# A change to a kernel

A Trainium2 kernel in raw Bass. Each change is traced through the code before it is run; then its result is given, and at the end why.

## The inputs

From the reference program:

~~~python
kernel_name = 'mk_lm_tower_d1_tok_ids1024_r4_3b31d1'
~~~

The reference program's inputs, by name, type and shape:

~~~text
x: int32 [8, 512]
L0_tok_W: float32 [50257, 256]
L0_attn_WQ_w: float32 [256, 256]
L0_attn_WQ_b: float32 [256]
L0_attn_WK_w: float32 [256, 256]
L0_attn_WK_b: float32 [256]
L0_attn_WV_w: float32 [256, 256]
L0_attn_WV_b: float32 [256]
L0_attn_Wo_w: float32 [256, 256]
L0_attn_Wo_b: float32 [256]
L0_ffn_router_w: float32 [256, 8]
L0_ffn_w1: float32 [8, 256, 256]
L0_ffn_w2: float32 [8, 256, 256]
L0_ffn_shared_gate_up: float32 [256, 512]
L0_ffn_shared_down: float32 [256, 256]
L0_ffn_shared_gate_w: float32 [256, 1]
~~~

## The kernel

This version passes the check below. Parts that the changes do not touch are left out, as marked.

~~~python
from contextlib import ExitStack
import concourse.bass as bass
from concourse import mybir
F32 = mybir.dt.float32
F32R = mybir.dt.float32r
BF16 = mybir.dt.bfloat16
I32 = mybir.dt.int32
U32 = mybir.dt.uint32
ALU = mybir.AluOpType
ACT = mybir.ActivationFunctionType
AX = mybir.AxisListType
P = 128
NB, T, D = 8, 512, 256
H, DK = 16, 16
E, F = 8, 256
TB, DC = T // P, D // P
HH = 4
HG = H // HH
CH = E + 1
STEPS = 12
LOOP_FIRST = 2
HALF = DK // 2
TERMS_Q = (0, 0, 1, 0, 2, 1)
TERMS_K = (0, 1, 0, 2, 0, 1)
NT = len(TERMS_Q)
KS = NT * DK
KM = KS + 3
STORES = 16 * TB // 2
LOADS = 2 * NT * 16
EPS = 1e-5
NEG = -3.0e38
SCALE = 1.0 / DK ** 0.5
MAX_FILLS = ((3,), (2,), (0, 1))
NF = HH * len(MAX_FILLS)
ROUND_KEYS = ((0,), (1,), (2, 3))
NR = len(ROUND_KEYS)
MOE_LAST = 4 * CH + 1
def max_fills(i):
    if i >= 8:
        return []
    return [3 * (i // 2) + 2] if i % 2 else [3 * (i // 2), 3 * (i // 2) + 1]
def moe_step(s, i):
    return (-2, STEPS * 3 + i - 3) if s == 0 else (-1, STEPS * (s - 1) + i - 3)
# ... lines 44 to 71 left out
    def __init__(self, t, fixed=None):
        self.t = t
        n = t if fixed is None else fixed
        self.n = n
        self.early = 0 <= n + 2 < NB
        self.nxt = 0 <= n + 1 < NB
        self.att = 0 <= n < NB
        self.epi = 0 <= n - 1 < NB
        self.tail = 0 <= n - 2 < NB
        self.has = {2: self.early, 1: self.nxt, 0: self.att, -1: self.epi, -2: self.tail}
    def count(self, per, d, k):
        if isinstance(self.t, int):
            return min(max((self.t + d) * per + k, 0), NB * per)
        assert (LOOP_FIRST + d) * per + k > 0
        return self.t * per + (d * per + k)
    def held(self, eng, per, d, k):
        value = self.count(per, d, k)
        return value if isinstance(value, int) else eng.snap(eng.to_reg(value))
def lm_block_kernel(nc, x, table, pe, cos, sin2, wqkv, bqkv, wo, bo, wr, w1, w2, wgu, wdn, out, loop):
    ctx = ExitStack()
    with ctx:
        def sb(name, shape, dt=F32):
            return ctx.enter_context(nc.sbuf_tensor(name, shape, dt))
        def bank(name, n=1):
            return ctx.enter_context(nc.psum_tensor(name, [P, n, 512], F32))
        def sem(name):
            return ctx.enter_context(nc.semaphore(name))
        parts_dram = nc.dram_tensor("qk_parts", (3, 4, P, T), BF16, kind="Internal").ap()
        base_dram = nc.dram_tensor("pe_plus_bias", (T, D), F32, kind="Internal").ap()
        ident = sb("ident", [P, P])
        identb = sb("identb", [P, P], BF16)
        causal = sb("causal", [P, T], BF16)
        cos_sb = sb("cos_sb", [P, TB, HALF])
        sin_sb = sb("sin_sb", [P, TB, DK])
        bias = sb("bias", [P, 3 * D])
        spread = sb("spread", [P, CH, P], BF16)
        iota8 = sb("iota8", [P, E])
        minus_half = sb("minus_half", [P, TB])
# ... lines 110 to 118 left out
        res = sb("res", [P, TB, D])
        h1 = sb("h1", [P, TB, D])
        o_tok = sb("o_tok", [P, TB, D])
        v_new = sb("v_new", [P, TB, D])
        v_aug = sb("v_aug", [P, TB, H, DK + 1])
# ... lines 124 to 134 left out
        k_terms = sb("k_terms", [P, HG, HH, T], BF16)
# ... lines 136 to 157 left out
        cw_parts = sb("cw_parts", [P, TB, P], BF16)
# ... lines 159 to 162 left out
        bank_fg = bank("bank_fg", 2)
        bank_y = bank("bank_y", 2)
        go = sem("go")
        s_ld = sem("s_ld"); s_cd = sem("s_cd"); s_cp = sem("s_cp"); s_cv = sem("s_cv"); s_cq = sem("s_cq")
        s_wd = [sem("s_wd0"), sem("s_wd1")]
        s_we = [sem("s_we0"), sem("s_we1")]
        s_wh = sem("s_wh"); s_wl = sem("s_wl"); s_ea = sem("s_ea"); s_base = sem("s_base")
        s_tab = sem("s_tab"); s_idx = sem("s_idx"); s_gat = sem("s_gat")
        s_tabr = sem("s_tabr"); s_idxr = sem("s_idxr"); s_gatr = sem("s_gatr")
# ... lines 172 to 188 left out
        READ = {"plain": (s_mr, HG * NF), "router": (s_lg, 3), "heads": (s_on, HG), "weights": (s_ce, 1),
                "spread": (s_cb, CH), "maxima": (s_me, HG)}
        USES = ring_uses()
        def ring_bank(use):
            return USES.index(use) % 2
# ... lines 194 to 207 left out
        def rounds(eng, body):
            for n in range(-2, LOOP_FIRST):
                body(Round(n))
            if loop:
                with eng.Fori(LOOP_FIRST, NB - 2) as t:
                    body(Round(t, fixed=3))
            else:
                for n in range(LOOP_FIRST, NB - 2):
                    body(Round(n))
            for n in range(NB - 2, NB + 2):
                body(Round(n))
        def seq(ap, r, d):
            if isinstance(r.t, int):
                return ap[r.t + d:r.t + d + 1]
            return ap[bass.ds(r.t + d, 1)]
        def weight_pieces():
            cut = []
            def rows(w):
                return w.rearrange("(c p) n -> p c n", p=P)
            for c in range(DC):
                cut.append((rows(wqkv)[:, c, 0:512], wqkv_h[:, c, 0:512], wqkv_l[:, c, 0:512], 512))
            cut.append((rows(wqkv)[:, :, 512:768], wqkv_h[:, :, 512:768], wqkv_l[:, :, 512:768], 512))
            cut.append((rows(wo), wo_h[:], wo_l[:], 512))
            cut.append((rows(wr), wr_h[:], wr_l[:], DC * (E + 2)))
            for c in range(DC):
                cut.append((rows(wgu)[:, c, :], wgu_h[:, c, :], wgu_l[:, c, :], 512))
            cut.append((rows(wdn), wdn_h[:], wdn_l[:], 512))
            for e in range(E):
                cut.append((rows(w1[e]), w1_h[:, :, e, :], w1_l[:, :, e, :], 512))
                cut.append((rows(w2[e]), w2_h[:, :, e, :], w2_l[:, :, e, :], 512))
            return cut
        def stage(n, width):
            flat = h1[:].rearrange("p k d -> p (k d)")[:, 512 * (n % 2):512 * (n % 2) + width]
            return flat if width == 512 and weight_shape(n) == 1 else flat.rearrange("p (c n) -> p c n", c=DC)
        def weight_shape(n):
            return 1 if len(weight_pieces()[n][1].shape) == 2 else 2
        block = ctx.enter_context(nc.Block())
        @block.sync
        def _(sp):
            sp.dma_start(cos_sb[:], cos.rearrange("(k p) c -> p k c", p=P)).then_inc(s_ld, 16)
            sp.dma_start(sin_sb[:], sin2.rearrange("(k p) c -> p k c", p=P)).then_inc(s_ld, 16)
            sp.dma_start(bias[:], bqkv.rearrange("(a n) -> a n", a=1).broadcast_to([P, 3 * D])).then_inc(s_ld, 16)
            sp.dma_start(res[:], pe.rearrange("(k p) d -> p k d", p=P)).then_inc(s_cd, 16)
            sp.dma_start(v_new[:, 0, :], bo.rearrange("(a n) -> a n", a=1).broadcast_to([P, D])).then_inc(s_cd, 16)
            pieces = weight_pieces()
            for n, (src, _, _, width) in enumerate(pieces[:FIRST_PIECES]):
                if n >= 2:
                    sp.wait_ge(s_wl, n - 1)
                sp.dma_start(stage(n, width), src).then_inc(s_wd[n % 2], 16)
            sp.wait_ge(s_base, 1)
            sp.dma_start(base_dram.rearrange("(k p) d -> p k d", p=P), res[:]).then_inc(s_cd, 16)
            sp.wait_ge(s_cd, 48)
            def body(r):
                if r.att:
                    load_terms(r, 0, 3)
                if r.tail:
                    sp.wait_ge(s_fin, r.count(2, -2, 2))
                    sp.dma_start(seq(out, r, -2).rearrange("a (k p) d -> p (a k) d", p=P), o_tok[:]).then_inc(s_out, 16)
                if r.att:
                    load_maxima(r, 0, 1)
                if r.nxt:
                    for k in range(TB):
                        sp.wait_ge(s_pl, r.count(TB, 1, k + 1))
                        sp.wait_ge(s_pm, r.count(TB, 1, k + 1))
                        sp.wait_ge(s_ph, r.count(TB, 1, k + 1))
                        sp.wait_ge(s_terms[3], r.count(LOADS, 0, LOADS))
                        cols = slice((k % 2) * P, (k % 2 + 1) * P)
                        sp.dma_start(parts_dram[:, :, :, k * P:(k + 1) * P].rearrange("a c p t -> p (a c) t"),
                                     parts[:, :, :, cols].rearrange("p a c t -> p (a c) t")).then_inc(s_pw[k % 2], 16)
                    load_terms(r, 1, 0)
                if r.att:
                    load_maxima(r, 0, 2)
                if r.nxt:
                    load_terms(r, 1, 1)
                if r.early:
                    x_read, x2_read, divided = r.held(sp, 1, 2, 0), r.held(sp, 1, -1, 1), r.held(sp, TB, 2, 0)
                    sp.wait_ge(s_xt, x_read)
                    sp.wait_ge(s_x2t, x2_read)
                    sp.wait_ge(s_pl, divided)
                    sp.dma_start(h_in[:], pe.rearrange("(k p) d -> p k d", p=P)).then_inc(s_tab, 16)
                    sp.wait_ge(s_gat, r.count(64, 2, 0))
                    sp.dma_start(idx[:], seq(x, r, 2).rearrange("a p k -> (a p) k")).then_inc(s_idx, 16)
                if r.att:
                    sp.wait_ge(s_h1, r.count(2, 0, 0))
                    sp.dma_start(res[:], base_dram.rearrange("(k p) d -> p k d", p=P)).then_inc(s_tabr, 16)
                    sp.wait_ge(s_gatr, r.count(64, 0, 0))
                    sp.dma_start(idx_res[:], seq(x, r, 0).rearrange("a p k -> (a p) k")).then_inc(s_idxr, 16)
                    load_maxima(r, 0, 3)
                if r.nxt:
                    load_terms(r, 1, 2)
                    load_maxima(r, 1, 0)
            def load_maxima(r, d, g):
                turned, scored = r.held(sp, HG, d, g + 1), r.held(sp, HG * STEPS, d - 1, STEPS * (g + 1))
                sp.wait_ge(s_me, turned)
                sp.wait_ge(s_sf, scored)
                for a in range(3):
                    sp.dma_start(q_terms[KS + a:KS + a + 1, g, :, :], max_rows[HH * a:HH * (a + 1), :]).then_inc(s_mrow[g], 16)
            def load_terms(r, d, g):
                stored, scored = r.held(sp, STORES, d, STORES), r.held(sp, HG * STEPS, d - 1, STEPS * (g + 1))
                sp.wait_ge(s_pw[0], stored)
                sp.wait_ge(s_pw[1], stored)
                sp.wait_ge(s_sf, scored)
                rows = slice((g % 2) * 64, (g % 2) * 64 + 64)
                for j in range(NT):
                    for c, terms, dst in ((0, TERMS_Q, q_terms), (2, TERMS_K, k_terms)):
                        sp.dma_start(dst[DK * j:DK * (j + 1), g, :, :],
                                     parts_dram[terms[j], c + g // 2, rows, :].rearrange("(h i) t -> i h t", i=DK))\
                            .then_inc(s_terms[g], 16)
# ... lines 316 to 318 left out
        def _(pe_eng):
            t_eng = pe_eng
            def product(dst, lh, ll, rh, rl, first, last):
                t_eng.matmul(dst, lh, rh, start=first, stop=False, skip_group_check=True)
                t_eng.matmul(dst, lh, rl, start=False, stop=False, skip_group_check=True)
                return t_eng.matmul(dst, ll, rh, start=False, stop=last, skip_group_check=True)
            def plain_scores(r, d, g, f):
                head = f // len(MAX_FILLS)
                use = ("plain", d, NF * g + f)
                t_eng.wait_ge(s_terms[g], r.count(LOADS, d, LOADS))
                t_eng.wait_ge(*ring_free(r, use))
                off = 0
                for qb in MAX_FILLS[f % len(MAX_FILLS)]:
                    last = t_eng.matmul(ring[:, ring_bank(use), off:off + (qb + 1) * P], q_terms[0:KS, g, head, qb * P:(qb + 1) * P],
                                        k_terms[0:KS, g, head, 0:(qb + 1) * P], start=True, stop=True)
                    off += (qb + 1) * P
                last.then_inc(s_mf, 1)
            def scores(r, g, i):
                t_eng.wait_ge(s_mrow[g], r.count(48, 0, 48))
                t_eng.wait_ge(s_exp, r.count(HG * STEPS, 0, STEPS * g + i))
                off = 0
                for kb in ROUND_KEYS[i // HH]:
                    n = T - kb * P
                    last = t_eng.matmul(bank_s[:, 0, off:off + n], k_terms[0:KM, g, i % HH, kb * P:(kb + 1) * P],
                                        q_terms[0:KM, g, i % HH, kb * P:T], start=True, stop=True)
                    off += n
                last.then_inc(s_sf, 1)
            def probs_v(r, d, g, rd):
                t_eng.wait_ge(s_mask, r.count(HG * STEPS, d, STEPS * g + HH * rd + HH))
                t_eng.wait_ge(s_exp, r.count(HG * STEPS, d, STEPS * g + HH * rd + HH))
                t_eng.wait_ge(s_v, r.count(1, d, 1))
# ... lines 350 to 361 left out
            def turn(dst, src, last_sem):
                for c in range(DC):
                    for k in range(TB):
                        last = t_eng.transpose(dst[:, c, k * P:(k + 1) * P], src[:, k, c * P:(c + 1) * P], ident[:])
                last.then_inc(last_sem, 1)
# ... lines 367 to 396 left out
            def experts(r, d, m, part):
                c, k = m // 4, m % 4
                half = k // 2
                if part == 1 and m == 2:
                    spread_weights(r, d, 0)
                if k % 2 == 0 and c < CH:
                    i = 2 * c + half
                    if part == 0:
                        free = i if c == 0 or (c == 1 and half == 0) else i - 1
                        t_eng.wait_ge(s_gx, r.count(2 * CH, d, free))
                    if part == 0 and i == 0:
                        t_eng.wait_ge(s_x2h, r.count(2, d, 2))
                        t_eng.wait_ge(s_x2l, r.count(2, d, 2))
                        t_eng.wait_ge(s_qk, r.count(TB, d + 2, TB))
                        t_eng.wait_ge(s_vn, r.count(TB, d + 2, TB))
                        t_eng.wait_ge(s_h1, r.count(2, d, 2))
                        if r.n <= 1:
                            t_eng.wait_ge(s_wl, len(weight_pieces()))
                    cols = slice(half * P, half * P + P)
                    dc = part
                    if c == 0:
                        product(bank_fg[:, 0, :], wgu_h[:, dc, cols], wgu_l[:, dc, cols], x2_h[:, dc, :], x2_l[:, dc, :],
                                dc == 0, dc == DC - 1)
                        up = slice(F + half * P, F + half * P + P)
                        last = product(bank_fg[:, 1, :], wgu_h[:, dc, up], wgu_l[:, dc, up], x2_h[:, dc, :], x2_l[:, dc, :],
                                       dc == 0, dc == DC - 1)
                    else:
                        last = product(bank_fg[:, half, :], w1_h[:, dc, c - 1, cols], w1_l[:, dc, c - 1, cols],
                                       x2_h[:, dc, :], x2_l[:, dc, :], dc == 0, dc == DC - 1)
                    if part == 1:
                        last.then_inc(s_up, 1)
                if k % 2 == 1:
                    cc, half = (c - 1, 1) if k == 1 else (c, 0)
                    if 0 <= cc < CH:
                        i = 2 * cc + half
                        if part == 0:
                            t_eng.wait_ge(s_gl, r.count(2 * CH, d, i + 1))
                        if part == 0 and i == 0:
                            t_eng.wait_ge(s_pc, r.count(TB, d + 2, TB))
                            t_eng.wait_ge(s_ph, r.count(TB, d + 2, TB))
                        dd = part
                        cols = slice(dd * P, dd * P + P)
                        wh, wl = (wdn_h[:, half, cols], wdn_l[:, half, cols]) if cc == 0 else \
                                 (w2_h[:, half, cc - 1, cols], w2_l[:, half, cc - 1, cols])
                        last = product(bank_y[:, dd, :], wh, wl, a_h[:, half, :], a_l[:, half, :], i == 0, i == 2 * CH - 1)
                        if part == 1:
                            last.then_inc(s_dn, 1)
                if part == 1 and k == 3 and c + 1 < CH:
                    spread_weights(r, d, c + 1)
            def spread_weights(r, d, c):
                t_eng.wait_ge(s_ce, r.count(1, d, 1))
                t_eng.wait_ge(*ring_free(r, ("spread", d, c)))
                t_eng.matmul(ring[:, ring_bank(("spread", d, c)), :], spread[:, (c + CH - 1) % CH, :], cw_rows[:], start=True, stop=True)\
                    .then_inc(s_sp, 1)
            def body(r):
                for s in range(4):
                    for i in range(STEPS):
                        d, m = moe_step(s, i)
                        plain_d = 1 if s == 3 else 0
# ... lines 456 to 502 left out
                        if s == 0 and i == 7 and r.epi:
                            t_eng.wait_ge(s_oh, r.count(2, -1, 2))
                            t_eng.wait_ge(s_ol, r.count(2, -1, 2))
                            if r.n <= 1:
                                t_eng.wait_ge(s_wl, 4)
                            for k in range(TB):
                                for c in range(DC):
# ... lines 510 to 535 left out
                        if s == 1 and i == 1 and r.epi:
                            t_eng.wait_ge(s_x2h, r.count(2, -1, 2))
                            t_eng.wait_ge(s_x2l, r.count(2, -1, 2))
                            if r.n <= 1:
                                t_eng.wait_ge(s_wl, 5)
                            t_eng.wait_ge(*ring_free(r, ("router", -1, 0)))
                            for k in range(TB):
# ... lines 543 to 547 left out
                        if s == 1 and i == 4 and r.epi:
# ... lines 549 to 553 left out
                            last.then_inc(s_ct, 1)
            t_eng.wait_ge(go, 1)
            rounds(t_eng, body)
        @block.scalar
        def _(act):
            def split_weight(n):
                _, hi, _, width = weight_pieces()[n]
                if n < FIRST_PIECES:
                    act.wait_ge(s_wd[n % 2], 16 * (n // 2 + 1))
                else:
                    act.wait_ge(s_we[n % 2], 16 * ((n - FIRST_PIECES) // 2 + 1))
                nc.scalar.activation(hi, stage(n, width), ACT.Copy).then_inc(s_wh, 1)
            for n in range(FIRST_PIECES):
                split_weight(n)
            def experts(r, d, m):
                c, k = m // 4, m % 4
                i = 2 * c + k // 2
                if k % 2 == 1 and c < CH:
                    act.wait_ge(s_up, r.count(2 * CH, d, i + 1))
                    act.wait_ge(s_gl, r.count(2 * CH, d, i - 1))
                    if i < 2:
                        act.wait_ge(s_gl, r.count(2 * CH, d - 1, 2 * CH))
                    if i < 2:
                        act.wait_ge(s_rot, r.count(TB, d + 2, TB))
                    if i < 2:
                        act.wait_ge(s_yt, r.count(1, d - 1, 1))
                    nc.scalar.activation(hid[:, k // 2, :], bank_fg[:, 0 if c == 0 else k // 2, :], ACT.Tanh, scale=0.5)\
                        .then_inc(s_th, 1)
            def experts_high(r, d, m):
                c, k = m // 4, m % 4
                cc, half = (c, 0) if k == 2 else (c - 1, 1)
                if k % 2 == 0 and 0 <= cc < CH:
                    i = 2 * cc + half
                    act.wait_ge(s_g, r.count(2 * CH, d, i + 1))
                    act.wait_ge(s_dn, r.count(2 * CH, d, i - 1))
                    if i < 2:
                        act.wait_ge(s_qkv, r.count(TB, d + 2, TB))
                    if i < 2:
                        act.wait_ge(s_op, r.count(2, d, 2))
                    nc.scalar.activation(a_h[:, half, :], hid[:, half, :], ACT.Copy).then_inc(s_gh, 1)
            def weights_out(r, d, c):
                act.wait_ge(s_sp, r.count(CH, d, c + 1))
                if c >= 2:
                    act.wait_ge(s_g, r.count(2 * CH, d, 2 * (c - 1)))
                if c < 2:
                    act.wait_ge(s_qt, r.count(TB, d + 2, TB))
                if c < 2:
                    act.wait_ge(s_g, r.count(2 * CH, d - 1, 2 * CH))
                nc.scalar.activation(cb[:, c % 2, :], ring[:, ring_bank(("spread", d, c)), :], ACT.Copy).then_inc(s_cb, 1)
            def high(src, dst, sem_out):
                for c in range(DC):
                    nc.scalar.activation(dst[:, c, :], src[:, c, :], ACT.Copy).then_inc(sem_out, 1)
            def values(r, k):
                act.wait_ge(s_qkv, r.count(TB, 1, k + 1))
                act.wait_ge(s_v, r.count(1, 1, 0))
                if r.n < 0:
                    act.wait_ge(s_base, 1)
                nc.scalar.activation(v_new[:, k, :], bank_fg[:, 1, 0:D], ACT.Copy).then_inc(s_vn, 1)
            def body(r):
                for s in range(4):
                    for i in range(STEPS):
# ... lines 615 to 701 left out
                            act.wait_ge(s_pw[k % 2], r.count(STORES, 1, 16 * (k // 2)))
                            nc.scalar.activation(parts[:, 0, :, cols], turned.rearrange("p (c t) -> p c t", c=4),
                                                 ACT.Copy).then_inc(s_ph, 1)
                        n = FIRST_PIECES + STEPS * (s - 1) + i
                        if r.n == 0 and FIRST_PIECES <= n + 1 < len(weight_pieces()):
                            src, _, _, width = weight_pieces()[n + 1]
                            act.wait_ge(s_wl, n)
                            act.dma_start(stage(n + 1, width), src).then_inc(s_we[(n + 1) % 2], 16)
                        if r.n == 0 and FIRST_PIECES <= n < len(weight_pieces()):
                            split_weight(n)
            act.wait_ge(go, 1)
            rounds(act, body)
        @block.vector
        def _(dve):
            v = nc.vector
            v.memset(causal[:], 0.0).then_inc(s_cv, 1)
            v.memset(v_aug[:], 1.0).then_inc(s_cv, 1)
            v.memset(cw_parts[:], 0.0).then_inc(s_cv, 1)
            v.memset(bank_o[:, 0, :], 0.0).then_inc(s_cv, 1)
            v.memset(k_terms[KS:P, :, :, :].rearrange("p g h t -> p (g h t)"), 1.0).then_inc(s_cv, 1)
            dve.wait_ge(s_cp, 6)
            v.tensor_copy(identb[:], ident[:]).then_inc(s_cv, 1)
            dve.wait_ge(s_cv, 6)
            dve.wait_ge(s_ld, 48)
            v.memset(minus_half[:], -0.5).then_inc(go, 1)
            dve.wait_ge(s_cd, 32)
            v.tensor_tensor(res[:], res[:], v_new[:, 0:1, :].broadcast_to([P, TB, D]), ALU.add).then_inc(s_base, 1)
            def low_weight(n):
                _, hi, lo, width = weight_pieces()[n]
                dve.wait_ge(s_wh, n + 1)
                v.tensor_tensor(lo, stage(n, width), hi.bitcast(F32), ALU.subtract).then_inc(s_wl, 1)
            for n in range(FIRST_PIECES):
                low_weight(n)
            def row_statistics(src, ks):
                for k in ks:
                    last = v.bn_stats(stats[:, k, :], src[:, k, :])
                return last
            def variances(r, d, chain):
                summed = r.held(dve, N_OPS, d, 1)
                dve.wait_ge(go, 1)
                dve.wait_ge(chain, summed)
                for k in range(TB):
                    last = v.bn_aggr(mv[:, k, :], stats[:, k, :])
                last.then_inc(chain, 1)
                dve.wait_ge(chain, r.count(N_OPS, d, 2))
                v.tensor_scalar(var_eps[:], mv[:, :, 1], EPS, None, ALU.add).then_inc(chain, 1)
            def normalise(src, chain):
                for k in range(TB):
                    last = v.tensor_scalar(h_in[:, k, :], src[:, k, :], mv[:, k, 0:1], rstd[:, k:k + 1], ALU.subtract, ALU.mult)
                last.then_inc(chain, 1)
            def low(r, d, src, hi, lo, filled, sem_out):
                for c in range(DC):
                    dve.wait_ge(filled, r.count(2, d, c + 1))
                    v.tensor_tensor(lo[:, c, :], src[:, c, :], hi[:, c, :].bitcast(F32), ALU.subtract).then_inc(sem_out, 1)
            def maxima(r, d, g, f):
                filled = r.held(dve, HG * NF, d, NF * g + f + 1)
                dve.wait_ge(go, 1)
                dve.wait_ge(s_mf, filled)
                b, off = ring_bank(("plain", d, NF * g + f)), 0
                for qb in MAX_FILLS[f % len(MAX_FILLS)]:
                    n = (qb + 1) * P
                    last = v.tensor_tensor_reduce(ring[:, b, off:off + n], ring[:, b, off:off + n], causal[:, T - n:T], 1.0, NEG,
                                                  ALU.add, ALU.max, row_max[:, qb, f // len(MAX_FILLS):f // len(MAX_FILLS) + 1])
                    off += n
                last.then_inc(s_mr, 1)
            def experts(r, d, m):
                c, k = m // 4, m % 4
                if k % 2 == 1 and c < CH:
                    half, i = k // 2, 2 * c + k // 2
                    dve.wait_ge(s_th, r.count(2 * CH, d, i + 1))
                    op = v.scalar_tensor_tensor(out=hid[:, half, :], in0=hid[:, half, :], scalar=1.0,
                                                in1=bank_fg[:, 0 if c == 0 else half, :], op0=ALU.add, op1=ALU.mult)
                    if c == 0:
                        op.then_inc(s_gs, 1)
                        dve.wait_ge(s_gs, r.count(2, d, half + 1))
                        op = v.tensor_tensor(hid[:, half, :], hid[:, half, :], bank_fg[:, 1, :], ALU.mult)
                    op.then_inc(s_gx, 1)
                    if i > 0:
                        weigh(r, d, i)
                if m == 2:
                    weigh(r, d, 0)
                cc, half = (c, 0) if k == 2 else (c - 1, 1)
                if k % 2 == 0 and 0 <= cc < CH:
                    i = 2 * cc + half
                    dve.wait_ge(s_gh, r.count(2 * CH, d, i + 1))
                    v.tensor_tensor(a_l[:, half, :], hid[:, half, :], a_h[:, half, :].bitcast(F32), ALU.subtract).then_inc(s_gl, 1)
            def weigh(r, d, i):
                dve.wait_ge(s_gx, r.count(2 * CH, d, i + 1))
                dve.wait_ge(s_cb, r.count(CH, d, i // 2 + 1))
                v.tensor_tensor(hid[:, i % 2, :], hid[:, i % 2, :], cb[:, i // 2 % 2, :], ALU.mult).then_inc(s_g, 1)
            def shift_logits(r):
                lg = ring[:, ring_bank(("router", -1, 0)), 0:TB * (E + 2)].rearrange("p (k e) -> p k e", k=TB)
                dve.wait_ge(s_rt, r.count(1, -1, 1))
                v.tensor_reduce(nmax[:], lg[:, :, 0:E], AX.X, ALU.max).then_inc(s_lg, 1)
                dve.wait_ge(s_lg, r.count(3, -1, 1))
                dve.wait_ge(s_ex, r.count(1, -2, 1))
                v.tensor_tensor(logit[:, :, 0:E], lg[:, :, 0:E], nmax[:, :].unsqueeze(2).broadcast_to([P, TB, E]), ALU.subtract)\
                    .then_inc(s_lg, 1)
                v.tensor_scalar(logit[:, :, E:CH], lg[:, :, E:CH], -1.0, None, ALU.mult).then_inc(s_lg, 1)
            def route(r, part):
                done = [0 if part == 0 else CW_FIRST]
                def link(op):
                    done[0] += 1
                    op.then_inc(s_cw, 1)
                def linked():
                    dve.wait_ge(s_cw, r.count(CW_OPS, -1, done[0]))
                def linked_alone():
                    so_far = r.held(dve, CW_OPS, -1, done[0])
                    dve.wait_ge(go, 1)
                    dve.wait_ge(s_cw, so_far)
                if part == 0:
# ... lines 813 to 841 left out
                link(v.scalar_tensor_tensor(out=cw[:, :, 0:E], in0=pick[:], scalar=0.5, in1=pr[:], op0=ALU.mult, op1=ALU.mult))
                linked()
                dve.wait_ge(s_ct, r.count(1, -2, 1))
                link(v.tensor_copy(cw_parts[:, :, 0:CH], cw[:]))
                linked()
                link(v.tensor_tensor(cw_rest[:], cw[:], cw_parts[:, :, 0:CH], ALU.subtract))
                linked()
# ... lines 849 to 852 left out
            def body(r):
                for s in range(4):
                    for i in range(STEPS):
# ... lines 856 to 892 left out
                        if i == 3 and r.has[hd]:
# ... lines 894 to 897 left out
                            dve.wait_ge(s_ott, r.count(1, hd, 0))
                            if s == 1:
                                dve.wait_ge(s_out, r.count(16, -2, 16))
                            v.tensor_tensor(o_tok[:, :, hg * HH * DK:(hg + 1) * HH * DK].rearrange("p k (h w) -> p k h w", h=HH),
                                            ht[:, :, :, 0:DK], rec[:].unsqueeze(3).broadcast_to([P, TB, HH, DK]), ALU.mult)\
                                .then_inc(s_on, 1)
                        if s == 3 and i == 8 and r.early:
# ... lines 905 to 910 left out
                        if s == 0 and i == 7 and r.epi:
                            dve.wait_ge(s_gatr, r.count(64, -1, 64))
                            if r.n <= 1:
                                dve.wait_ge(s_wl, len(weight_pieces()))
                            for half in range(2):
                                ks = slice(2 * half, 2 * half + 2)
                                dve.wait_ge(s_op, r.count(2, -1, half + 1))
                                dve.wait_ge(s_fin, r.count(2, -2, half + 1))
                                v.tensor_tensor(h1[:, ks, :], bank_fg[:, half, :].rearrange("p (k d) -> p k d", k=2),
                                                res[:, ks, :], ALU.add).then_inc(s_h1, 1)
                                dve.wait_ge(s_h1, r.count(2, -1, half + 1))
                                last = row_statistics(h1, (2 * half, 2 * half + 1))
# ... lines 923 to 931 left out
                            low(r, -1, bank_y, x2_h, x2_l, s_x2h, s_x2l)
                        if s == 0 and i == 10 and r.nxt:
                            biased(r, 0)
                        if r.n == 0 and s >= 1:
                            n = FIRST_PIECES + STEPS * (s - 1) + i
                            if n < len(weight_pieces()):
                                low_weight(n)
            def biased(r, k):
                dve.wait_ge(s_qkv, r.count(TB, 1, k + 1))
                dve.wait_ge(s_yt, r.count(1, -2, 1))
                dve.wait_ge(s_rot, r.count(TB, 1, k))
                dve.wait_ge(s_gl, r.count(2 * CH, -2, 2 * CH))
                v.tensor_tensor(hid[:, 0, :], bank_fg[:, 0, :], bias[:, 0:2 * D], ALU.add).then_inc(s_qk, 1)
                dve.wait_ge(s_qk, r.count(TB, 1, k + 1))
                x = hid[:, 0, :].rearrange("p (h a w) -> p h a w", a=2, w=HALF)
                y = hid[:, 1, :].rearrange("p (h a w) -> p h a w", a=2, w=HALF)
                for a in range(2):
                    sn = sin_sb[:, k:k + 1, a * HALF:(a + 1) * HALF].broadcast_to([P, 2 * H, HALF])
                    op = v.tensor_tensor(y[:, :, a, :], x[:, :, 1 - a, :], sn, ALU.mult)
                op.then_inc(s_rs, 1)
            def rotated(r, k):
                dve.wait_ge(s_rs, r.count(TB, 1, k + 1))
                dve.wait_ge(s_rc, r.count(TB, 1, k + 1))
                v.tensor_tensor(cb[:, 0, :], cb[:, 0, :], hid[:, 1, :], ALU.add).then_inc(s_rot, 1)
            rounds(dve, body)
        @block.gpsimd
        def _(pool):
            g = nc.gpsimd
            g.memset(ident[:], 0.0).then_inc(s_cq, 1)
            g.memset(spread[:], 0.0).then_inc(s_cq, 1)
            pool.wait_ge(s_cq, 2)
            g.affine_select(out=ident[:], in_=ident[:], compare_op=ALU.not_equal, fill=1.0, base=0,
                            pattern=[[-1, P]], channel_multiplier=1).then_inc(s_cp, 1)
            for a in range(3):
                g.affine_select(out=spread[:], in_=spread[:], compare_op=ALU.not_equal, fill=1.0, base=-CH * a,
                                pattern=[[-1, CH], [0, P]], channel_multiplier=1).then_inc(s_cp, 1)
                pool.wait_ge(s_cp, a + 2)
            g.iota(iota8[:], pattern=[[1, E]], base=0, channel_multiplier=0,
                   allow_small_or_imprecise_dtypes=True).then_inc(s_cp, 1)
            pool.wait_ge(s_cv, 1)
            last = causal[:, T - P:T]
            g.affine_select(out=last, in_=last, compare_op=ALU.is_ge, fill=NEG, base=0,
                            pattern=[[-1, P]], channel_multiplier=1).then_inc(s_cp, 1)
            pool.wait_ge(go, 1)
            def gather(r, d, dst, tab, ids, row_ids, done):
                here = r.held(pool, 16, d, 16)
                pool.wait_ge(go, 1)
                pool.wait_ge(tab, here)
                pool.wait_ge(ids, here)
                for k in range(TB):
                    g.indirect_dma_start(out=dst[:, k, :], out_offset=None, in_=table,
                                         in_offset=bass.IndirectOffsetOnAxis(ap=row_ids[:, k:k + 1], axis=0),
                                         compute_op=ALU.add).then_inc(done, 16)
            def power(r, d, chain, pooled):
                pool.wait_ge(chain, r.count(N_OPS, d, 3))
                g.tensor_tensor(rstd[:], var_eps[:], minus_half[:], ALU.pow).then_inc(pooled, 1)
            def body(r):
                for s in range(4):
                    for i in range(STEPS):
                        d, m = moe_step(s, i)
                        if s == 0 and i == 1 and r.att:
                            projected, used = r.held(pool, TB, 0, TB), r.held(pool, HG * NR, 0, 0)
                            pool.wait_ge(go, 1)
                            pool.wait_ge(s_vn, projected)
                            pool.wait_ge(s_pv, used)
                            v_bias = bias[:, 2 * D:3 * D].rearrange("p (h w) -> p h w", h=H).unsqueeze(1)
                            g.tensor_tensor(v_aug[:, :, :, 0:DK], v_new[:].rearrange("p k (h w) -> p k h w", h=H),
                                            v_bias.broadcast_to([P, TB, H, DK]), ALU.add).then_inc(s_v, 1)
                        if s == 0 and i == 6 and r.tail:
                            pool.wait_ge(s_yo, r.count(1, -2, 1))
                            pool.wait_ge(s_h1, r.count(2, -2, 2))
                            for half in range(2):
                                ks = slice(2 * half, 2 * half + 2)
                                g.tensor_tensor(o_tok[:, ks, :], o_tok[:, ks, :], h1[:, ks, :], ALU.add).then_inc(s_fin, 1)
                        if s == 2 and i == 8 and r.early:
                            gather(r, 2, h_in, s_tab, s_idx, idx, s_gat)
                        if r.att:
                            rd, head = i // HH, i % HH
                            buf = probs1 if rd == 1 else probs0
                            written = r.held(pool, HG * STEPS, 0, STEPS * s + i + 1)
                            pool.wait_ge(go, 1)
                            pool.wait_ge(s_exp, written)
                            if rd == 2:
                                blk = buf[:, head, 0:T].rearrange("p (a c) -> p a c", a=2)[:, :, 0:P]
# ... lines 1016 to 1019 left out
                            g.affine_select(out=blk, in_=blk, compare_op=ALU.is_ge, fill=0.0, base=0,
                                            pattern=pattern, channel_multiplier=-1).then_inc(s_mask, 1)
                        if s == 3 and i == 8 and r.early:
                            power(r, 2, s_n1, s_n1p)
                        if s == 0 and i == 7 and r.epi:
                            power(r, -1, s_n2, s_n2p)
                        if s == 1 and 1 <= i <= TB and r.nxt:
                            k = i - 1
                            cols = slice((k % 2) * P, (k % 2 + 1) * P)
                            pool.wait_ge(s_pm, r.count(TB, 1, k + 1))
                            g.tensor_tensor(parts[:, 2, :, cols], split[:, k % 2, :].rearrange("p (c t) -> p c t", c=4),
                                            parts[:, 1, :, cols], ALU.subtract).then_inc(s_pl, 1)
                        k = {(0, 11): 0, (1, 0): 1, (1, 1): 2, (1, 2): 3}.get((s, i))
                        if k is not None and r.nxt:
                            pool.wait_ge(s_qk, r.count(TB, 1, k + 1))
                            pool.wait_ge(s_qt, r.count(TB, 1, k))
                            pool.wait_ge(s_g, r.count(2 * CH, -2, 2 * CH))
                            g.tensor_tensor(cb[:, 0, :].rearrange("p (h w) -> p h w", w=HALF),
                                            hid[:, 0, :].rearrange("p (h w) -> p h w", w=HALF),
                                            cos_sb[:, k:k + 1, :].broadcast_to([P, 4 * H, HALF]), ALU.mult).then_inc(s_rc, 1)
                        if s == 1 and i < TB and r.nxt:
                            k = i
                            cols = slice((k % 2) * P, (k % 2 + 1) * P)
                            rest = split[:, k % 2, :].rearrange("p (c t) -> p c t", c=4)
                            pool.wait_ge(s_pc, r.count(TB, 1, k + 1))
                            pool.wait_ge(s_ph, r.count(TB, 1, k + 1))
                            g.tensor_tensor(rest, rest, parts[:, 0, :, cols], ALU.subtract).then_inc(s_pr, 1)
                        if s == 2 and i == 4 and r.att:
                            gather(r, 0, res, s_tabr, s_idxr, idx_res, s_gatr)
            rounds(pool, body)
N_OPS = 4
CW_OPS, CW_FIRST = 17, 8
FIRST_PIECES = 5
def tables():
    import numpy as np
    f = np.float32
    pos = np.arange(T, dtype=f)[:, None]
    i = np.arange(D // 2, dtype=f)[None, :]
    ang = (pos / np.power(f(10000.0), f(2.0) * i / f(D))).astype(f)
    pe = np.zeros((T, D), f)
    pe[:, 0::2], pe[:, 1::2] = np.sin(ang), np.cos(ang)
    freq = f(1.0) / np.power(f(10000.0), f(2.0) * np.arange(HALF, dtype=f) / f(DK))
    rot = (pos * freq[None, :]).astype(f)
    return pe, np.cos(rot).astype(f), np.concatenate([-np.sin(rot), np.sin(rot)], 1).astype(f)
def kernel(**inputs):
# ... lines 1065 to 1068 left out
    pe, cos, sin2 = tables()
# ... lines 1070 to 1083 left out
    for name, value in layout.items():
        value = np.ascontiguousarray(value)
        arrays["in_" + name] = value
        args.append(nc.dram_tensor("in_" + name, value.shape, mybir.dt.from_np(value.dtype), kind="ExternalInput").ap())
    out = nc.dram_tensor("out_0", (NB, T, D), F32, kind="ExternalOutput").ap()
# ... lines 1089 to 1091 left out
LOOP = True
~~~

## The check

Each version is built for the chip and then run in the instruction-level simulator with its race detector on. The run must end, and the outputs must be finite and agree with the reference within bounds. A version can fail by a data race, a semaphore race, a deadlock, NaN or inf, wrong values, a read of memory that it has not written, or a refusal by the build. The simulator fills memory that was never written with NaN and refuses most reads of bytes that still belong to an earlier tile.

## Change 1, to the kernel above

~~~diff
--- before.py
+++ after.py
@@ -163,9 +163,9 @@
         bank_fg = bank("bank_fg", 2)
         bank_y = bank("bank_y", 2)
         go = sem("go")
-        s_ld = sem("s_ld"); s_cd = sem("s_cd"); s_cp = sem("s_cp"); s_cv = sem("s_cv"); s_cq = sem("s_cq")
-        s_wd = [sem("s_wd0"), sem("s_wd1")]
-        s_we = [sem("s_we0"), sem("s_we1")]
+        s_ld = sem("s_ld"); s_cd = sem("s_cd"); s_cp = sem("s_cp"); s_cv = sem("s_cv"); s_cs = sem("s_cs"); s_cq = sem("s_cq")
+        s_wd = [sem(f"s_wd{n}") for n in range(STAGES)]
+        s_cz = sem("s_cz")
         s_wh = sem("s_wh"); s_wl = sem("s_wl"); s_ea = sem("s_ea"); s_base = sem("s_base")
         s_tab = sem("s_tab"); s_idx = sem("s_idx"); s_gat = sem("s_gat")
         s_tabr = sem("s_tabr"); s_idxr = sem("s_idxr"); s_gatr = sem("s_gatr")
@@ -237,26 +237,22 @@
                 cut.append((rows(w2[e]), w2_h[:, :, e, :], w2_l[:, :, e, :], 512))
             return cut
         def stage(n, width):
-            flat = h1[:].rearrange("p k d -> p (k d)")[:, 512 * (n % 2):512 * (n % 2) + width]
+            home = (h1, o_tok)[n // 2 % 2]
+            flat = home[:].rearrange("p k d -> p (k d)")[:, 512 * (n % 2):512 * (n % 2) + width]
             return flat if width == 512 and weight_shape(n) == 1 else flat.rearrange("p (c n) -> p c n", c=DC)
         def weight_shape(n):
             return 1 if len(weight_pieces()[n][1].shape) == 2 else 2
         block = ctx.enter_context(nc.Block())
         @block.sync
         def _(sp):
-            sp.dma_start(cos_sb[:], cos.rearrange("(k p) c -> p k c", p=P)).then_inc(s_ld, 16)
-            sp.dma_start(sin_sb[:], sin2.rearrange("(k p) c -> p k c", p=P)).then_inc(s_ld, 16)
-            sp.dma_start(bias[:], bqkv.rearrange("(a n) -> a n", a=1).broadcast_to([P, 3 * D])).then_inc(s_ld, 16)
-            sp.dma_start(res[:], pe.rearrange("(k p) d -> p k d", p=P)).then_inc(s_cd, 16)
-            sp.dma_start(v_new[:, 0, :], bo.rearrange("(a n) -> a n", a=1).broadcast_to([P, D])).then_inc(s_cd, 16)
-            pieces = weight_pieces()
-            for n, (src, _, _, width) in enumerate(pieces[:FIRST_PIECES]):
-                if n >= 2:
-                    sp.wait_ge(s_wl, n - 1)
-                sp.dma_start(stage(n, width), src).then_inc(s_wd[n % 2], 16)
-            sp.wait_ge(s_base, 1)
-            sp.dma_start(base_dram.rearrange("(k p) d -> p k d", p=P), res[:]).then_inc(s_cd, 16)
-            sp.wait_ge(s_cd, 48)
+            def load_constants():
+                sp.dma_start(cos_sb[:], cos.rearrange("(k p) c -> p k c", p=P)).then_inc(s_ld, 16)
+                sp.dma_start(sin_sb[:], sin2.rearrange("(k p) c -> p k c", p=P)).then_inc(s_ld, 16)
+                sp.dma_start(bias[:], bqkv.rearrange("(a n) -> a n", a=1).broadcast_to([P, 3 * D])).then_inc(s_ld, 16)
+                sp.dma_start(res[:], pe.rearrange("(k p) d -> p k d", p=P)).then_inc(s_cd, 16)
+                sp.dma_start(v_new[:, 0, :], bo.rearrange("(a n) -> a n", a=1).broadcast_to([P, D])).then_inc(s_cd, 16)
+                sp.wait_ge(s_base, 1)
+                sp.dma_start(base_dram.rearrange("(k p) d -> p k d", p=P), res[:]).then_inc(s_cs, 16)
             def body(r):
                 if r.att:
                     load_terms(r, 0, 3)
@@ -287,8 +283,12 @@
                     sp.dma_start(h_in[:], pe.rearrange("(k p) d -> p k d", p=P)).then_inc(s_tab, 16)
                     sp.wait_ge(s_gat, r.count(64, 2, 0))
                     sp.dma_start(idx[:], seq(x, r, 2).rearrange("a p k -> (a p) k")).then_inc(s_idx, 16)
+                if r.n == -2:
+                    load_constants()
                 if r.att:
                     sp.wait_ge(s_h1, r.count(2, 0, 0))
+                    if r.n == 0:
+                        sp.wait_ge(s_cs, 16)
                     sp.dma_start(res[:], base_dram.rearrange("(k p) d -> p k d", p=P)).then_inc(s_tabr, 16)
                     sp.wait_ge(s_gatr, r.count(64, 0, 0))
                     sp.dma_start(idx_res[:], seq(x, r, 0).rearrange("a p k -> (a p) k")).then_inc(s_idxr, 16)
@@ -449,6 +449,8 @@
                 t_eng.matmul(ring[:, ring_bank(("spread", d, c)), :], spread[:, (c + CH - 1) % CH, :], cw_rows[:], start=True, stop=True)\
                     .then_inc(s_sp, 1)
             def body(r):
+                if r.n == 0:
+                    t_eng.wait_ge(s_cz, 7)
                 for s in range(4):
                     for i in range(STEPS):
                         d, m = moe_step(s, i)
@@ -556,13 +558,20 @@
             rounds(t_eng, body)
         @block.scalar
         def _(act):
+            def load_weight(n):
+                if n >= len(weight_pieces()):
+                    return
+                piece, _, _, width = weight_pieces()[n]
+                if n >= STAGES:
+                    act.wait_ge(s_wl, n - STAGES + 1)
+                act.dma_start(stage(n, width), piece).then_inc(s_wd[n % STAGES], 16)
             def split_weight(n):
+                load_weight(n + STAGES - 1)
                 _, hi, _, width = weight_pieces()[n]
-                if n < FIRST_PIECES:
-                    act.wait_ge(s_wd[n % 2], 16 * (n // 2 + 1))
-                else:
-                    act.wait_ge(s_we[n % 2], 16 * ((n - FIRST_PIECES) // 2 + 1))
+                act.wait_ge(s_wd[n % STAGES], 16 * (n // STAGES + 1))
                 nc.scalar.activation(hi, stage(n, width), ACT.Copy).then_inc(s_wh, 1)
+            for n in range(STAGES - 1):
+                load_weight(n)
             for n in range(FIRST_PIECES):
                 split_weight(n)
             def experts(r, d, m):
@@ -702,12 +711,8 @@
                             act.wait_ge(s_pw[k % 2], r.count(STORES, 1, 16 * (k // 2)))
                             nc.scalar.activation(parts[:, 0, :, cols], turned.rearrange("p (c t) -> p c t", c=4),
                                                  ACT.Copy).then_inc(s_ph, 1)
-                        n = FIRST_PIECES + STEPS * (s - 1) + i
-                        if r.n == 0 and FIRST_PIECES <= n + 1 < len(weight_pieces()):
-                            src, _, _, width = weight_pieces()[n + 1]
-                            act.wait_ge(s_wl, n)
-                            act.dma_start(stage(n + 1, width), src).then_inc(s_we[(n + 1) % 2], 16)
-                        if r.n == 0 and FIRST_PIECES <= n < len(weight_pieces()):
+                        n = FIRST_PIECES + STEPS * (s - 2) + i
+                        if r.n == -1 and s >= 2 and n < len(weight_pieces()):
                             split_weight(n)
             act.wait_ge(go, 1)
             rounds(act, body)
@@ -715,17 +720,11 @@
         def _(dve):
             v = nc.vector
             v.memset(causal[:], 0.0).then_inc(s_cv, 1)
-            v.memset(v_aug[:], 1.0).then_inc(s_cv, 1)
-            v.memset(cw_parts[:], 0.0).then_inc(s_cv, 1)
             v.memset(bank_o[:, 0, :], 0.0).then_inc(s_cv, 1)
-            v.memset(k_terms[KS:P, :, :, :].rearrange("p g h t -> p (g h t)"), 1.0).then_inc(s_cv, 1)
-            dve.wait_ge(s_cp, 6)
-            v.tensor_copy(identb[:], ident[:]).then_inc(s_cv, 1)
-            dve.wait_ge(s_cv, 6)
+            dve.wait_ge(s_cp, 3)
+            dve.wait_ge(s_cv, 2)
             dve.wait_ge(s_ld, 48)
-            v.memset(minus_half[:], -0.5).then_inc(go, 1)
-            dve.wait_ge(s_cd, 32)
-            v.tensor_tensor(res[:], res[:], v_new[:, 0:1, :].broadcast_to([P, TB, D]), ALU.add).then_inc(s_base, 1)
+            v.tensor_copy(identb[:], ident[:]).then_inc(go, 1)
             def low_weight(n):
                 _, hi, lo, width = weight_pieces()[n]
                 dve.wait_ge(s_wh, n + 1)
@@ -842,6 +841,8 @@
                 link(v.scalar_tensor_tensor(out=cw[:, :, 0:E], in0=pick[:], scalar=0.5, in1=pr[:], op0=ALU.mult, op1=ALU.mult))
                 linked()
                 dve.wait_ge(s_ct, r.count(1, -2, 1))
+                if r.n <= 1:
+                    dve.wait_ge(s_cz, 7)
                 link(v.tensor_copy(cw_parts[:, :, 0:CH], cw[:]))
                 linked()
                 link(v.tensor_tensor(cw_rest[:], cw[:], cw_parts[:, :, 0:CH], ALU.subtract))
@@ -898,6 +899,8 @@
                             dve.wait_ge(s_ott, r.count(1, hd, 0))
                             if s == 1:
                                 dve.wait_ge(s_out, r.count(16, -2, 16))
+                            if r.n == 0:
+                                dve.wait_ge(s_wl, len(weight_pieces()))
                             v.tensor_tensor(o_tok[:, :, hg * HH * DK:(hg + 1) * HH * DK].rearrange("p k (h w) -> p k h w", h=HH),
                                             ht[:, :, :, 0:DK], rec[:].unsqueeze(3).broadcast_to([P, TB, HH, DK]), ALU.mult)\
                                 .then_inc(s_on, 1)
@@ -932,10 +935,12 @@
                             low(r, -1, bank_y, x2_h, x2_l, s_x2h, s_x2l)
                         if s == 0 and i == 10 and r.nxt:
                             biased(r, 0)
-                        if r.n == 0 and s >= 1:
-                            n = FIRST_PIECES + STEPS * (s - 1) + i
-                            if n < len(weight_pieces()):
-                                low_weight(n)
+                        if r.n == -2 and s == 3 and i == 11:
+                            dve.wait_ge(s_cd, 32)
+                            v.tensor_tensor(res[:], res[:], v_new[:, 0:1, :].broadcast_to([P, TB, D]), ALU.add).then_inc(s_base, 1)
+                        n = FIRST_PIECES + STEPS * (s - 2) + i
+                        if r.n == -1 and s >= 2 and n < len(weight_pieces()):
+                            low_weight(n)
             def biased(r, k):
                 dve.wait_ge(s_qkv, r.count(TB, 1, k + 1))
                 dve.wait_ge(s_yt, r.count(1, -2, 1))
@@ -958,24 +963,29 @@
         def _(pool):
             g = nc.gpsimd
             g.memset(ident[:], 0.0).then_inc(s_cq, 1)
-            g.memset(spread[:], 0.0).then_inc(s_cq, 1)
+            g.memset(minus_half[:], -0.5).then_inc(s_cq, 1)
             pool.wait_ge(s_cq, 2)
             g.affine_select(out=ident[:], in_=ident[:], compare_op=ALU.not_equal, fill=1.0, base=0,
                             pattern=[[-1, P]], channel_multiplier=1).then_inc(s_cp, 1)
-            for a in range(3):
-                g.affine_select(out=spread[:], in_=spread[:], compare_op=ALU.not_equal, fill=1.0, base=-CH * a,
-                                pattern=[[-1, CH], [0, P]], channel_multiplier=1).then_inc(s_cp, 1)
-                pool.wait_ge(s_cp, a + 2)
             g.iota(iota8[:], pattern=[[1, E]], base=0, channel_multiplier=0,
                    allow_small_or_imprecise_dtypes=True).then_inc(s_cp, 1)
             pool.wait_ge(s_cv, 1)
             last = causal[:, T - P:T]
             g.affine_select(out=last, in_=last, compare_op=ALU.is_ge, fill=NEG, base=0,
                             pattern=[[-1, P]], channel_multiplier=1).then_inc(s_cp, 1)
-            pool.wait_ge(go, 1)
+            def attention_constants():
+                g.memset(spread[:], 0.0).then_inc(s_cz, 1)
+                g.memset(v_aug[:], 1.0).then_inc(s_cz, 1)
+                g.memset(cw_parts[:], 0.0).then_inc(s_cz, 1)
+                g.memset(k_terms[KS:P, :, :, :].rearrange("p g h t -> p (g h t)"), 1.0).then_inc(s_cz, 1)
+                for a in range(3):
+                    pool.wait_ge(s_cz, 4 + a)
+                    g.affine_select(out=spread[:], in_=spread[:], compare_op=ALU.not_equal, fill=1.0, base=-CH * a,
+                                    pattern=[[-1, CH], [0, P]], channel_multiplier=1).then_inc(s_cz, 1)
             def gather(r, d, dst, tab, ids, row_ids, done):
                 here = r.held(pool, 16, d, 16)
-                pool.wait_ge(go, 1)
+                if r.n > -2:
+                    pool.wait_ge(go, 1)
                 pool.wait_ge(tab, here)
                 pool.wait_ge(ids, here)
                 for k in range(TB):
@@ -986,14 +996,17 @@
                 pool.wait_ge(chain, r.count(N_OPS, d, 3))
                 g.tensor_tensor(rstd[:], var_eps[:], minus_half[:], ALU.pow).then_inc(pooled, 1)
             def body(r):
+                if r.n == -1:
+                    pool.wait_ge(go, 1)
                 for s in range(4):
                     for i in range(STEPS):
-                        d, m = moe_step(s, i)
                         if s == 0 and i == 1 and r.att:
                             projected, used = r.held(pool, TB, 0, TB), r.held(pool, HG * NR, 0, 0)
                             pool.wait_ge(go, 1)
                             pool.wait_ge(s_vn, projected)
                             pool.wait_ge(s_pv, used)
+                            if r.n == 0:
+                                pool.wait_ge(s_cz, 7)
                             v_bias = bias[:, 2 * D:3 * D].rearrange("p (h w) -> p h w", h=H).unsqueeze(1)
                             g.tensor_tensor(v_aug[:, :, :, 0:DK], v_new[:].rearrange("p k (h w) -> p k h w", h=H),
                                             v_bias.broadcast_to([P, TB, H, DK]), ALU.add).then_inc(s_v, 1)
@@ -1021,6 +1034,8 @@
                                             pattern=pattern, channel_multiplier=-1).then_inc(s_mask, 1)
                         if s == 3 and i == 8 and r.early:
                             power(r, 2, s_n1, s_n1p)
+                        if r.n == -2 and s == 3 and i == 11:
+                            attention_constants()
                         if s == 0 and i == 7 and r.epi:
                             power(r, -1, s_n2, s_n2p)
                         if s == 1 and 1 <= i <= TB and r.nxt:
@@ -1049,7 +1064,8 @@
             rounds(pool, body)
 N_OPS = 4
 CW_OPS, CW_FIRST = 17, 8
-FIRST_PIECES = 5
+FIRST_PIECES = 3
+STAGES = 4
 def tables():
     import numpy as np
     f = np.float32
~~~

### Trace

1. Hunks in order.
- Semaphores: `s_cs`, `s_cz` added; `s_wd` grows to 4; `s_we` goes.
- `stage`: four slots, in `h1` and `o_tok`.
- Sync prologue: constant loads become `load_constants()`; weight loads leave SP; the `base_dram` store increments `s_cs`.
- Sync body: `load_constants()` is called in round -2, after the `r.early` block; round 0 waits `s_cs` 16.
- PE body: round 0 waits `s_cz` 7.
- Scalar: `load_weight` on the ACT queue, three pieces ahead; later pieces are split in round -1, s>=2.
- Vector prologue: memsets of `v_aug`, `cw_parts`, `k_terms`, `minus_half` leave; `go` rides on the `identb` copy; the `res` add moves to round -2, s=3, i=11.
- `route` waits `s_cz`; the `o_tok` write in round 0 waits `s_wl`; `low_weight` moves to round -1.
- Pool: `minus_half` memset in the prologue; `attention_constants()` in round -2; the prologue `go` wait is removed and comes back at round -1.
- `FIRST_PIECES = 3`, `STAGES = 4`.

2. Is `go` still reached? The vector engine raises it after `dve.wait_ge(s_cp, 3)`, `dve.wait_ge(s_cv, 2)`, `dve.wait_ge(s_ld, 48)`.
- `s_cp`: ident select, iota, causal select give 3.
- `s_cv`: two memsets give 2.
- `s_ld`: the three DMAs of `load_constants()`, now issued in round -2 of the sync engine.
- In `Round(-2)` only `early` is true (n+2 = 0). The sync waits ahead of `load_constants()` are `s_xt` count(1,2,0) = 0, `s_x2t` count(1,-1,1) = max(-2,0) = 0, `s_pl` 0, `s_gat` 0.
All are met at once, the three loads issue, `s_ld` reaches 48 and `go` is raised without a cycle.

3. Is there a cycle through `s_base`? `load_constants` ends with `sp.wait_ge(s_base, 1)`. The vector engine increments it at round -2, s=3, i=11, after `s_cd` 32 (two DMAs already issued).
- To get there it runs `low_weight(0..2)`, needing `s_wh` 1..3 from the scalar prologue, which precedes `act.wait_ge(go, 1)`.
- Its round -2 work on `h_in` depends on the gather, which needs `s_tab` 16 and `s_idx` 16; both DMAs are issued before `load_constants()`.
The sync engine holds back nothing printed that the vector engine needs in round -2. The vector body lines for s=3, i=8 are left out.

4. Weight ring by hand. Pieces: 2+1+1+1+2+1+16 = 24. Slot n%4: 0 and 1 are `h1` halves, 2 and 3 are `o_tok` halves; each tensor holds 1024 elements per row, so 512*(n%2)+512 fits.
- Prologue: loads 0, 1, 2. `split_weight(0)` loads 3 with no wait, waits `s_wd[0]` 16. `split_weight(1)` loads 4 after `s_wl` 1. `split_weight(2)` loads 5 after `s_wl` 2. The vector engine gives `s_wl` 1 and 2 only after `go`, which step 2 shows independent of the scalar engine.
- Middle: `split_weight(10)` loads 13 into slot 1 after `s_wl` 10, meaning piece 9 (slot 1) was subtracted; that subtraction followed `s_wh` 10, so both readers are done. It then waits `s_wd[2]` 48: pieces 2, 6, 10.
- Last: n = 3+12(s-2)+i reaches 23 at s=3, i=8; loads 24 to 26 return early. `s_wl` ends at 24.
Each `s_wd` has one DMA in flight, since load n+4 follows the split of n. The Trainium skill, "DMA: Bandwidth & Descriptors", asks for exactly one semaphore per in-flight slot. ACT issues plain fp32 copies here, which that queue allows.

5. Can the ring lock against the rest of round -1? The scalar engine at step (s,i) needs `s_wl` n, which the vector engine gives at the end of the previous step; the vector engine at (s,i) needs `s_wh` n+1 from the end of the scalar step (s,i). A cycle needs a vector instruction at one step waiting on scalar work of a later step, or the reverse by two steps. Round -1 at s>=2 holds `early` and `nxt` work whose lines in both bodies are left out. The printed lines form no cycle.

6. Staging against real users of `h1` and `o_tok`.
- `o_tok` first real write: vector, round 0, behind the new `s_wl` 24. That count implies all 24 DMAs and both readers finished.
- `h1` write in round 1 keeps `dve.wait_ge(s_wl, len(weight_pieces()))`.
- `wqkv` is pieces 0 to 2, still inside `FIRST_PIECES`; `qkv` is left out. `wo` (piece 3) and `wr` (piece 4) keep PE waits `s_wl` 4 and 5.
Both homes are guarded.

7. The `res`/`v_new` chain. The add reads `v_new[:, 0:1, :]` after `s_cd` 32; `s_cd` now has only those two DMAs, so 32 is its full value. `values` overwrites `v_new` in round -1 behind `act.wait_ge(s_base, 1)`. The store reads `res` after `s_base`; the round 0 reload reads `base_dram` and overwrites `res` after `s_cs` 16. The removed `sp.wait_ge(s_cd, 48)` is thus replaced.

8. `minus_half`. Written by the pool memset, followed by `pool.wait_ge(s_cq, 2)`, read by `power` on pool later. Ordered by that wait; no dependence on `go` remains.

9. Pool in round -2 without `go`. The gather touches `h_in`, `idx`, `table` behind `tab` and `ids`. `power` waits on `s_n1` 3 from the vector engine. `cos_sb` and `bias` are read from round -1 on, after `if r.n == -1: pool.wait_ge(go, 1)`, and `go` follows `s_ld` 48. The removed `d, m = moe_step(s, i)` has no printed user in the pool body; lines 1016 to 1019 are left out.

10. `attention_constants`. Four memsets give `s_cz` 4; the selects wait 4, 5, 6 and bring it to 7. All increments come from one engine, and 4 is met only with all four memsets done, so each select on `spread` follows its predecessor. The Trainium skill, "GPSIMD Engine Reference", warns that consecutive Pool instructions are no barrier; these waits supply one.
- All operands are SBUF; `bank_o` stays on the vector engine. `k_terms[KS:P]` starts at partition 96, 32 partitions, 8192 bf16 each.
- Readers: `scores` reads `k_terms[0:KM]` from round 0, behind PE's `s_cz` 7. `plain_scores` in round -1 reads rows 0:96 only, and `load_terms` writes rows 0:96 only, disjoint from the memset.
- `v_aug`: pool add in round 0 waits `s_cz` 7; `probs_v` follows `s_v`.
- `spread`: first read with d=-1 in round 1. `cw_parts`: `route` waits `s_cz` 7 in round 1.
Every moved write precedes its first printed access.

11. Does `go` still cover what it did? It follows `s_cv` 2 (`causal`, `bank_o`) and `s_cp` 3 (`ident`, `iota8`, causal select), and fires when the `identb` copy completes. `iota8` and `causal` are read on the vector engine after those waits.

12. Weighing. No printed line gives a certain fault. A possible one is a deadlock in round -1, where the weight ring interleaves with unprinted scalar and vector steps; a lesser one is a race in those lines. The riskiest new access is the staging DMA into `o_tok`, closed by `dve.wait_ge(s_wl, len(weight_pieces()))` in round 0. The forecast is a pass.

Verdict before the run: it passes the check (chance of passing: 72 in 100).

### Result

The version failed with a data race.

~~~text
RaceCondition: Serialization hazard (Pool instruction with Q7 core 6 writing SBUF partitions 96-111 then Pool instruction with Q7 core 0 writing SBUF partitions 96-111): the earlier instruction is Pool instruction #18 and engine Pool is only synchronized with Pool instructions through #10 when the current instruction issues; two Q7 cores both reading, or both writing, the same 16 SBUF partitions at the same time can corrupt data and hang the Pool engine (seen on trn2 hardware). Make the Pool engine wait for the earlier instruction's completion before it issues the current one.
Earlier instruction:
I-11082 :  PL Memset out=[dt.bfloat16@cw_parts_set:[[512, 128], [1, 512]]] mode=Const constant=0  update:S[s_cz]++1
Current instruction:
I-11083 :  PL Memset out=[dt.bfloat16@k_terms_set+786432:[[8192, 32], [1, 8192]]] mode=Const constant=16256  update:S[s_cz]++1
~~~

## Trying a fix

The message names two Pool memsets in `attention_constants`: the earlier on `cw_parts` (#18), the current on `k_terms`. Pool counts its Q7 cores from the operand's start partition. `cw_parts` starts at 0, so core 6 writes partitions 96-111. `k_terms[KS:P]` starts at 6 * 16 = 96, so core 0 writes 96-111. Core 0 may finish its share of `cw_parts` and start on `k_terms` while core 6 still writes; Pool is synchronized only through #10. Change 1 moved this memset from the vector engine to Pool, and its first wait, `s_cz` 4, comes after it. One repair is to wait for all three preceding memsets, `s_cz` 3, before the `k_terms` memset. The selects already wait for it. No other printed Pool compute operand starts off partition 0.

~~~diff
--- before.py
+++ after.py
@@ -978,4 +978,5 @@
                 g.memset(v_aug[:], 1.0).then_inc(s_cz, 1)
                 g.memset(cw_parts[:], 0.0).then_inc(s_cz, 1)
+                pool.wait_ge(s_cz, 3)
                 g.memset(k_terms[KS:P, :, :, :].rearrange("p g h t -> p (g h t)"), 1.0).then_inc(s_cz, 1)
                 for a in range(3):
~~~

`s_cz` reaches 3 only when the memsets of `spread`, `v_aug` and `cw_parts` are complete, and all three are issued before the wait, so it cannot deadlock. Every core is then free before core 0 touches partition 96. The total stays 7, and the first select still waits for 4. What remains is a second fault in the weight ring of round -1 or in left-out lines, which this early stop may have hidden; a pass is more likely. Chance of passing: 84 in 100.

The patched version passed the check.

The run confirms that `pool.wait_ge(s_cz, 3)` cures the fault and that no further one was behind it in this check; the patched version was not run on a chip. The wait is real order. It gives up the overlap of the `k_terms` memset with the tail of the earlier memsets. Returning that memset to the vector engine would also separate the pair, but would take back part of the change.

## Why change 1 failed

The deciding rule comes from the message: two Q7 cores must not both write, or both read, the same 16 SBUF partitions at once. It holds even where the two instructions touch different tensors.

In the passing kernel both memsets were `v.memset`, so no Q7 core was involved.

The message reports corruption and hangs on trn2. A chip was not run.

The trace in hindsight. Step 10 went wrong. It noted that "`k_terms[KS:P]` starts at partition 96, 32 partitions", cited the warning that consecutive Pool instructions are no barrier, and said of it "these waits supply one". The first such wait, `pool.wait_ge(s_cz, 4 + a)`, comes after all four memsets, so the sentence holds for the selects only. The step compared accesses tensor by tensor and assumed, without checking, that back-to-back Pool writes to different tensors need no order. Step 12 carried the error on with "No printed line gives a certain fault": the two memsets at fault are printed in the diff.

Step 5 has its condition for a cycle the wrong way round. A scalar instruction ahead of the split of its step that waits on vector work of the next step already closes a cycle, because `low_weight` at the end of the vector step needs that split. A vector instruction that waits on scalar work of the next step ahead of its split closes none.

Step 3 says that `load_constants` ends with `sp.wait_ge(s_base, 1)`; the store to `base_dram` follows that wait. Neither slip bears on the fault.

The counts of step 4 recount correctly: 24 pieces, `s_wl` 10, `s_wd[2]` 48, n = 23 at s=3, i=8. The round -1 deadlock raised in steps 5 and 12 did not arise: the patched version keeps those lines unchanged and passed.

To carry over. When work moves onto the Pool engine, compare the partitions that each instruction reads and writes with those of the Pool instructions that may still be running, even across different tensors. Where two reads or two writes start at different partitions and their ranges overlap, check that a wait on the earlier instruction's completion or an explicit drain stands between them.
